# A change to a kernel

A Trainium2 kernel in raw Bass. Each change is traced through the code before it is run; then its result is given, and at the end why.

## The inputs

From the reference program:

~~~python
kernel_name = 'mk_adaln_ffn_d1_seqx_r2_032373'
_drawn_inputs = setup_inputs
def setup_inputs(seed: int=0):
    np.random.seed(seed)
    _w = jnp.asarray
    def _rec_inputs():
        import jax
        import jax.numpy as jnp
        _rk = jax.random.key(seed)
        x = -0.000125 + 0.9999 * jax.random.normal(jax.random.fold_in(_rk, 1), (2, 2048, 512), jnp.float32)
        _lenS = 2048 - jax.random.randint(jax.random.fold_in(_rk, 7), (2,), 0, max(1, 2048 // 4) + 1, jnp.int32)
        _lenS2 = 2048 - jax.random.randint(jax.random.fold_in(_rk, 8), (2,), 0, max(1, 2048 // 4) + 1, jnp.int32)
        cond_1024 = jax.random.uniform(jax.random.fold_in(_rk, 11), (2, 512), jnp.float32, 0.0, 0.999927)
        return (x, cond_1024)
    x, cond_1024 = _rec_inputs()
    def _L0_cond_setup():
        import jax, jax.numpy as jnp
        import numpy as np
        DT = 0.001
        key = jax.random.key(seed)
        k1, k2 = jax.random.split(key)
        inputs = jax.random.normal(k1, (16, 1024, 512), dtype=jnp.float32)
        initial_state = jax.random.uniform(k2, (16, 512), dtype=jnp.float32)
        return {'inputs': inputs, 'initial_state': initial_state}
    _L0_cond_all = _L0_cond_setup()
    _L0_cond_in = {k: v for k, v in _L0_cond_all.items() if k in ()}
    del _L0_cond_all
    def _L0_ffn_setup():
        import jax, jax.numpy as jnp
        import numpy as np
        B, S, D = (4, 1024, 512)
        N_EXPERTS, EXPERT_SIZE = (16, 128)
        WIDTH = N_EXPERTS * EXPERT_SIZE
        key = jax.random.key(seed)
        k_x, k_w1, k_w2, k_g = jax.random.split(key, 4)
        x = jax.random.normal(k_x, (B, S, D), dtype=jnp.float32)
        w1 = jax.random.normal(k_w1, (D, WIDTH), dtype=jnp.float32) / np.sqrt(D).astype(np.float32)
        b1 = jnp.zeros((WIDTH,), dtype=jnp.float32)
        w2 = jax.random.normal(k_w2, (WIDTH, D), dtype=jnp.float32) / np.sqrt(WIDTH).astype(np.float32)
        b2 = jnp.zeros((D,), dtype=jnp.float32)
        return {'x': x, 'w1': w1, 'b1': b1, 'w2': w2, 'b2': b2}
    _L0_ffn_all = _L0_ffn_setup()
    _L0_ffn_in = {k: v for k, v in _L0_ffn_all.items() if k in ('w1', 'b1', 'w2', 'b2')}
    del _L0_ffn_all
    return {'x': x, 'cond_1024': cond_1024, 'L0_ffn_w1': _L0_ffn_in['w1'], 'L0_ffn_b1': _L0_ffn_in['b1'], 'L0_ffn_w2': _L0_ffn_in['w2'], 'L0_ffn_b2': _L0_ffn_in['b2']}
def setup_inputs(seed=0):
    import zlib
    import numpy as np
    out = dict(_drawn_inputs(seed))
    spreads = {'L0_ffn_b1': (0.0, 0.8), 'L0_ffn_b2': (0.0, 0.8)}
    factors = {}
    for name, (base, spread) in spreads.items():
        noise = np.random.default_rng([zlib.crc32(name.encode()), seed]).standard_normal(out[name].shape)
        drawn = base * np.exp(spread * noise) if base else spread * noise
        out[name] = jnp.asarray(drawn.astype(out[name].dtype))
    for name, factor in factors.items():
        out[name] = (out[name] * factor).astype(out[name].dtype)
    return out
~~~

## The kernel

This version passes the check below. Parts that the changes do not touch are left out, as marked.

~~~python
from contextlib import ExitStack
import numpy as np
import concourse.bass as bass
from concourse import mybir
ALU = mybir.AluOpType
ACT = mybir.ActivationFunctionType
AXIS = mybir.AxisListType
F32 = mybir.dt.float32
BF16 = mybir.dt.bfloat16
I32 = mybir.dt.int32
P = 128
DT = 0.001
PER_DT = float(np.float32(1.0 / float(np.float32(DT))))
def spike_ffn(nc, x, x_turned, cond, cond_cols, w1, w_pairs, b1_cols, b2, out):
    B, S, D = x.shape
    F = w1.shape[1]
    BLK = S // P
    DC = D // P
    FC = F // P
    NE = B * DC
    ROWS = B * S
    XQ = 4
    TQ = BLK // XQ
    XH = 8
    TH = BLK // XH
    WQ = 4
    STRIP = 32
    STRIPS = P // STRIP
    BY_HAND = 8
    WARM = 8
    FAR = 4.0 * ROWS
    NEVER = 1.0e30
    assert BLK == 16 and D == 512 and B == 2 and F == 2048
    x_blk = x.rearrange("b (p t) d -> b p t d", t=BLK)
    out_blk = out.rearrange("b (p t) d -> b p t d", t=BLK)
    out_rows = out.rearrange("b s d -> (b s) d")
    x_rows = x.rearrange("b s d -> (b s) d")
    x_sixteen = x_turned.rearrange("b d (k t) -> (b d k) t", t=BLK)
    def piece(q):
        return slice(q * TQ, (q + 1) * TQ)
    with ExitStack() as ctx:
        def sb(name, shape, dt=F32):
            return ctx.enter_context(nc.sbuf_tensor(name, shape, dt))
        def sem(name):
            return ctx.enter_context(nc.semaphore(name))
        def psum(name):
            return ctx.enter_context(nc.psum_tensor(name, [P, 512], F32))
        x_sb = [sb(f"x_sb{b}", [P, BLK, D]) for b in range(B)]
        w_sb = sb("w_sb", [P, FC, 2, D])
        w1_sb = sb("w1_sb", [P, DC, F])
        total_two = [sb(f"total_two{b}", [P, TH, D]) for b in range(B)]
        total = [sb(f"total{b}", [P, D]) for b in range(B)]
        block_sum = sb("block_sum", [P, B, DC, P + 1])
        under = [sb(f"under{b}", [P, DC, P]) for b in range(B)]
        idle_part = sb("idle_part", [P, D])
        idle_base = sb("idle_base", [P, D])
        idle_row = sb("idle_row", [P, D])
        b2_row = sb("b2_row", [P, D])
        block_hot = [sb(f"block_hot{b}", [P, DC, P], BF16) for b in range(B)]
        block_hot_t = [sb(f"block_hot_t{b}", [P, DC, P], BF16) for b in range(B)]
        token_under = sb("token_under", [P, NE, BLK + 1], BF16)
        token_hot = sb("token_hot", [P, NE, BLK], BF16)
        many = sb("many", [P, BLK])
        many_run = [sb(f"many_run{b}", [P, BLK], BF16) for b in range(B)]
        grid = [sb(f"grid{b}", [P, 2 * BLK], BF16) for b in range(B)]
        member_run = [sb(f"member_run{b}", [P, DC], BF16) for b in range(B)]
        place_hot = [sb(f"place_hot{b}", [P, DC, P], BF16) for b in range(B)]
        facts_high = sb("facts_high", [P, NE, 3], BF16)
        facts_low = sb("facts_low", [P, NE, 3], BF16)
        w1_at = [sb(f"w1_at{b}", [P, 1], I32) for b in range(B)]
        place_fact = [sb(f"place_fact{b}", [P, 2]) for b in range(B)]
        place_slot = [sb(f"place_slot{b}", [P, P]) for b in range(B)]
        spk_t = sb("spk_t", [P, DC, P])
        ident = sb("ident", [P, P])
        ident_b = sb("ident_b", [P, P], BF16)
        ones_b = sb("ones_b", [P, P], BF16)
        upper_b = sb("upper_b", [P, P], BF16)
        up_to = sb("up_to", [P, P])
        ones = sb("ones", [P, P])
        token_keep = sb("token_keep", [P, DC * BLK], BF16)
        b1_col = sb("b1_col", [P, FC])
        relu_b1 = sb("relu_b1", [P, FC])
        minus_relu_b1 = sb("minus_relu_b1", [P, FC])
        start_c = sb("start_c", [P, NE])
        goal = sb("goal", [P, 2, NE])
# ... lines 86 to 129 left out
        w2_sb = w_sb[:, :, 1, :]
        hidden = [w_sb[:, m // 4, 0, m % 4 * P:(m % 4 + 1) * P] for m in range(FC)]
        table_row = [w_sb[:, 4 + c, 0, :] for c in range(DC)]
        new_row = w_sb[:, 8, 0, :]
        again = x_sb[0]
        own_x = again[:, 0, :]
        own_run = again[:, 1, :]
# ... lines 137 to 172 left out
        ps_checks = ps_table[DC - 1]
        x_in = [[sem(f"x_in{b}_{h}") for h in range(XH)] for b in range(B)]
        w_in = [sem(f"w_in{m}") for m in range(FC)]
        w2_first_in = sem("w2_first_in")
        w1_in = sem("w1_in")
        w1_got = [sem(f"w1_got{b}") for b in range(B)]
        start_in = sem("start_in")
        b1_in = sem("b1_in")
        b2_in = sem("b2_in")
        const_ready = sem("const_ready")
        ones_ready = sem("ones_ready")
        pool_step = sem("pool_step")
        dve_step = sem("dve_step")
        act_step = sem("act_step")
        scaled_ready = sem("scaled_ready")
        b1_ready = sem("b1_ready")
        relu_b1_ready = sem("relu_b1_ready")
        first_columns_ready = sem("first_columns_ready")
        table_hidden_ready = sem("table_hidden_ready")
        table_summed = sem("table_summed")
        table_rows_ready = sem("table_rows_ready")
        totals_ready = sem("totals_ready")
        totals_summed = sem("totals_summed")
        blocks_compared = sem("blocks_compared")
        sums_ready = sem("sums_ready")
        idle_part_cleared = sem("idle_part_cleared")
        b2_first_in = sem("b2_first_in")
        idle_part_ready = sem("idle_part_ready")
        sixteen_listed = sem("sixteen_listed")
        sixteen_got = [sem(f"sixteen_got{b}") for b in range(B)]
        token_ready = sem("token_ready")
        blocks_picked = sem("blocks_picked")
        blocks_turned = sem("blocks_turned")
        blocks_copied = sem("blocks_copied")
        tokens_counted = sem("tokens_counted")
        general_run = sem("general_run")
        general_before = sem("general_before")
        general_numbered = sem("general_numbered")
        given_back = sem("given_back")
        members_counted = sem("members_counted")
        members_before = sem("members_before")
        places_ready = sem("places_ready")
        places_summed = sem("places_summed")
        places_listed = sem("places_listed")
        slots_placed = sem("slots_placed")
        rows_summed = sem("rows_summed")
        rows_copied = sem("rows_copied")
        singles_listed = sem("singles_listed")
        general_listed = sem("general_listed")
        general_got = sem("general_got")
        odd_ready = sem("odd_ready")
        checks_summed = sem("checks_summed")
        redo_ready = sem("redo_ready")
        strip_first_ready = sem("strip_first_ready")
        strips_summed = sem("strips_summed")
        strips_copied = sem("strips_copied")
        idle_summed = sem("idle_summed")
        idle_copied = sem("idle_copied")
        idle_added = [[sem(f"idle_added{b}_{q}") for q in range(XQ)] for b in range(B)]
        idle_stored = [sem(f"idle_stored{b}") for b in range(B)]
        hidden_summed = sem("hidden_summed")
        hidden_ready = sem("hidden_ready")
        out_summed = sem("out_summed")
        row_ready = sem("row_ready")
        singles_scattered = sem("singles_scattered")
        general_scattered = sem("general_scattered")
        again_init_in = sem("again_init_in")
        again_turned = sem("again_turned")
        again_at_ready = sem("again_at_ready")
        again_got = sem("again_got")
        again_spk_ready = sem("again_spk_ready")
        again_spk_turned = sem("again_spk_turned")
        again_spk_copied = sem("again_spk_copied")
        again_hidden_summed = sem("again_hidden_summed")
        again_hidden_ready = sem("again_hidden_ready")
        again_out_summed = sem("again_out_summed")
        again_row_ready = sem("again_row_ready")
        again_scattered = sem("again_scattered")
        passed = sem("passed")
        loop_step = sem("loop_step")
        def over(ap, n):
            return ap.rearrange("p (t o) -> p t o", o=1).to_broadcast([P, ap.shape[1], n])
        def along(ap, m):
            return ap.rearrange("p (o k) -> p o k", o=1).to_broadcast([P, m, ap.shape[1]])
        def own(b):
            return slice(b * DC, (b + 1) * DC)
        def redo_count(eng):
            return eng.value_load(redo_i[0:1, 0:1], min_val=1, max_val=BLK + 1)
        block = ctx.enter_context(nc.Block())
        @block.sync
        def _(sp):
            def load_pair(m):
                sp.dma_start(w_sb[:, m, :, :], w_pairs[m * P:(m + 1) * P, :, :]).then_inc(w_in[m], 16)
            def load_x(h):
                b, half = h // XH, h % XH
                tokens = slice(half * TH, (half + 1) * TH)
                sp.dma_start(x_sb[b][:, tokens, :], x_blk[b, :, tokens, :]).then_inc(x_in[b][half], 16)
            sp.dma_start(w_sb[:, 0, 0, :], w_pairs[0:P, 0, :]).then_inc(w_in[0], 16)
            sp.dma_start(w_sb[:, 0, 1, :], w_pairs[0:P, 1, :]).then_inc(w2_first_in, 16)
            load_pair(1)
            sp.dma_start(start_c[:, :], cond_cols).then_inc(start_in, 16)
            load_x(0)
            load_pair(2)
            load_x(1)
            for m in range(3, 8):
                load_pair(m)
                load_x(2 * m - 4)
                if m < 7:
                    load_x(2 * m - 3)
            load_pair(8)
            load_x(11)
            load_x(12)
            load_pair(9)
            load_x(13)
            load_pair(10)
            load_x(14)
            load_x(15)
            for m in range(11, FC):
                load_pair(m)
            sp.dma_start(b2_row[:, :], b2.rearrange("(o d) -> o d", o=1).to_broadcast([P, D])).then_inc(b2_in, 16)
            def store_idle(b, q):
                sp.wait_ge(idle_added[b][q], 1)
                sp.dma_start(out_blk[b, :, piece(q), :], x_sb[b][:, piece(q), :]).then_inc(idle_stored[b], 16)
            for b, q in ((0, 0), (0, 2), (0, 3), (0, 1), (1, 0), (1, 1), (1, 2), (1, 3)):
                store_idle(b, q)
            for b in range(B):
                sp.wait_ge(idle_stored[b], 16 * XQ)
            sp.wait_ge(singles_scattered, 16 * NE)
            sp.wait_ge(general_scattered, 16)
        @block.gpsimd
        def _(pool):
            steps = [0]
            def chain(ins):
                steps[0] += 1
                ins.then_inc(pool_step, 1)
                pool.wait_ge(pool_step, steps[0])
            chain(pool.memset(ones[:, :], 1.0))
            pool.sem_inc(ones_ready, 1)
            chain(pool.memset(ident[:, :], 0.0))
            chain(pool.memset(ident_b[:, :], 0.0))
            chain(pool.memset(ones_b[:, :], 1.0))
            pool.iota(part_i[:, :], pattern=[[1, 1]], base=0, channel_multiplier=1).then_inc(const_ready, 1)
            pool.iota(name_i[:, :], pattern=[[1, P + 1]], base=0, channel_multiplier=0).then_inc(const_ready, 1)
            pool.iota(sixteen_i[:, :], pattern=[[P * P, NE]], base=0, channel_multiplier=P).then_inc(const_ready, 1)
            pool.affine_select(out=up_to[:, :], in_=ones[:, :], compare_op=ALU.is_ge, fill=0.0, base=0,
                               pattern=[[1, P]], channel_multiplier=-1).then_inc(const_ready, 1)
            pool.wait_ge(first_columns_ready, 1)
            pool.affine_select(out=ident[:, :], in_=ident[:, :], compare_op=ALU.not_equal, fill=1.0, base=0,
                               pattern=[[-1, P]], channel_multiplier=1).then_inc(const_ready, 1)
            pool.affine_select(out=ident_b[:, :], in_=ident_b[:, :], compare_op=ALU.not_equal, fill=1.0, base=0,
                               pattern=[[-1, P]], channel_multiplier=1).then_inc(const_ready, 1)
            pool.affine_select(out=upper_b[:, :], in_=ones_b[:, :], compare_op=ALU.is_gt, fill=0.0, base=0,
                               pattern=[[1, P]], channel_multiplier=-1).then_inc(const_ready, 1)
            last_row = pool.to_reg(ROWS - 1)
            def get_sixteens(b):
                pool.wait_ge(sixteen_listed, b + 1)
                for c in range(DC):
                    col = b * DC + c
                    pool.indirect_dma_start(out=rates[:, col, :], out_offset=None, in_=x_sixteen,
                                            in_offset=bass.IndirectOffsetOnAxis(ap=sixteen_at[:, col:col + 1], axis=0)
                                            ).then_inc(sixteen_got[b], 16)
            def get_w1(b):
                pool.wait_ge(places_listed, b + 1)
                pool.indirect_dma_start(out=w1_got_rows[b], out_offset=None, in_=w1,
                                        in_offset=bass.IndirectOffsetOnAxis(ap=w1_at[b][:, :], axis=0)
                                        ).then_inc(w1_got[b], 16)
            def add_row(to, row):
                pool.indirect_dma_start(out=out_rows, out_offset=bass.IndirectOffsetOnAxis(ap=to, axis=0),
                                        in_=row, in_offset=None, bounds_check=last_row, oob_is_err=False,
                                        compute_op=ALU.add).then_inc(singles_scattered, 16)
            def add_idle(b, begin, end):
                for t in range(begin, end):
                    chain(pool.tensor_tensor(x_sb[b][:, t, :], x_sb[b][:, t, :], idle_row[:, :], ALU.add))
                    if t % TQ == TQ - 1:
                        pool.sem_inc(idle_added[b][t // TQ], 1)
            get_sixteens(0)
            get_sixteens(1)
            get_w1(0)
            pool.wait_ge(idle_copied, 1)
            add_idle(0, 0, 5)
            get_w1(1)
            add_idle(0, 5, 8)
            pool.wait_ge(singles_listed, 1)
            for b in range(B):
                if b == 1:
                    pool.wait_ge(general_listed, 1)
                    pool.indirect_dma_start(out=general_x[:, :], out_offset=None, in_=x_rows,
                                            in_offset=bass.IndirectOffsetOnAxis(ap=from_general[:, :], axis=0)
                                            ).then_inc(general_got, 16)
                pool.wait_ge(idle_stored[b], 16 * XQ)
                for c in range(DC):
                    col = b * DC + c
                    pool.wait_ge(table_rows_ready, c + 1)
                    add_row(to_single[:, col:col + 1], table_row[c])
            pool.wait_ge(redo_ready, 1)
            redo = redo_count(pool)
            pool.wait_ge(row_ready, 1)
            pool.indirect_dma_start(out=out_rows, out_offset=bass.IndirectOffsetOnAxis(ap=to_general[:, :], axis=0),
                                    in_=new_row, in_offset=None, bounds_check=last_row, oob_is_err=False
                                    ).then_inc(general_scattered, 16)
            with pool.If(redo > 1):
                pool.wait_ge(singles_scattered, 16 * NE)
                pool.wait_ge(general_scattered, 16)
                pool.dma_start(w1_sb[:, :, :], w1.rearrange("(c p) f -> p c f", p=P)).then_inc(w1_in, 16)
                pool.dma_start(own_init, cond.rearrange("(o b) d -> o b d", o=1).to_broadcast([P, B, D])).then_inc(
                    again_init_in, 16)
                for b in range(B):
                    with pool.Fori(1, redo) as tile:
                        pool.wait_ge(again_at_ready, tile + b * BLK)
                        pool.sem_inc(passed, 1)
                        pool.indirect_dma_start(out=own_x, out_offset=None, in_=x_rows,
                                                in_offset=bass.IndirectOffsetOnAxis(ap=own_at_i[:, :], axis=0)
                                                ).then_inc(again_got, 16)
                        pool.wait_ge(again_row_ready, tile + b * BLK)
                        pool.sem_inc(passed, 1)
                        pool.indirect_dma_start(out=out_rows,
                                                out_offset=bass.IndirectOffsetOnAxis(ap=own_at_i[:, :], axis=0),
                                                in_=own_row, in_offset=None, bounds_check=last_row,
                                                oob_is_err=False).then_inc(again_scattered, 16)
                        pool.wait_ge(again_scattered, tile * 16 + b * BLK * 16)
                        pool.sem_inc(passed, 1)
                    pool.sem_inc(passed, 1)
                pool.sem_inc(passed, 1)
        @block.scalar
        def _(act):
            steps = [0]
            def chain(ins):
                steps[0] += 1
                ins.then_inc(act_step, 1)
                act.wait_ge(act_step, steps[0])
            act.dma_start(b1_col[:, :], b1_cols).then_inc(b1_in, 16)
            def table_chunk(m, part):
                act.wait_ge(w_in[m], 16)
                weights = table_hidden[:, m, part]
                chain(act.activation(weights, weights, ACT.Relu, bias=b1_col[:, m:m + 1], scale=PER_DT))
                act.activation(weights, weights, ACT.Identity, bias=minus_relu_b1[:, m:m + 1]).then_inc(table_hidden_ready, 1)
            def copy_blocks(b):
                act.wait_ge(blocks_turned, b + 1)
                act.activation(block_hot_t[b][:, :, :], ps_small[:, :].rearrange("p (c k) -> p c k", c=DC),
                               ACT.Copy).then_inc(blocks_copied, 1)
            def copy_sums(b):
                act.wait_ge(blocks_compared, b + 1)
                act.activation(block_sum[:, b, :, 1:P + 1], ps_turn[:, :].rearrange("p (c k) -> p c k", c=DC),
                               ACT.Copy).then_inc(sums_ready, 1)
            act.wait_ge(idle_part_cleared, 1)
# ... lines 418 to 423 left out
            for half in range(2):
                table_chunk(1, slice(half * 2 * P, (half + 1) * 2 * P))
            for m in range(2, FC):
                table_chunk(m, slice(0, D))
                if m == 6:
# ... lines 429 to 433 left out
                if m == 13:
# ... lines 435 to 437 left out
                    act.wait_ge(idle_summed, 1)
                    act.activation(idle_row[:, :], ps_idle[:, :], ACT.Copy).then_inc(idle_copied, 1)
            def relu_hidden(m, summed, count, ready):
                act.wait_ge(summed, count)
                act.activation(hidden[m], ps_hidden[m % 2][:, 0:P], ACT.Relu,
                               bias=b1_col[:, m:m + 1], scale=PER_DT).then_inc(ready, 1)
            act.wait_ge(table_summed, FC)
            act.activation(table_row[0], ps_table[0][:, :], ACT.Copy).then_inc(table_rows_ready, 1)
            for m in range(FC):
                relu_hidden(m, hidden_summed, m + 1, hidden_ready)
                if 1 <= m < DC:
# ... lines 449 to 451 left out
            with act.If(redo > 1):
                for b in range(B):
                    with act.Fori(1, redo) as tile:
                        act.wait_ge(again_spk_turned, tile + b * BLK)
                        act.activation(spk_t[:, :, :], ps_small[:, :].rearrange("p (c k) -> p c k", c=DC),
                                       ACT.Copy).then_inc(again_spk_copied, 1)
                        for m in range(FC):
                            relu_hidden(m, again_hidden_summed, tile * FC + (b * BLK * FC - FC + m + 1),
                                        again_hidden_ready)
                    act.sem_inc(passed, 1)
# ... lines 462 to 464 left out
        def _(dve):
            steps = [0]
            def chain(ins):
                steps[0] += 1
                ins.then_inc(dve_step, 1)
                dve.wait_ge(dve_step, steps[0])
# ... lines 471 to 484 left out
            def first_columns():
                dve.wait_ge(b1_in, 16)
                dve.tensor_scalar(minus_relu_b1[:, :], b1_col[:, :], -1.0, 0.0, ALU.mult, ALU.min).then_inc(b1_ready, 1)
                dve.wait_ge(w_in[0], 16)
                weights = table_hidden[:, 0, 0:P]
                chain(dve.tensor_scalar(weights, weights, PER_DT, b1_col[:, 0:1], ALU.mult, ALU.add))
                dve.wait_ge(b1_ready, 1)
                dve.tensor_scalar(weights, weights, 0.0, minus_relu_b1[:, 0:1], ALU.max, ALU.add).then_inc(
                    first_columns_ready, 1)
            def idle_by_hand(m):
                if m == 0:
                    dve.wait_ge(relu_b1_ready, 1)
                    dve.wait_ge(b2_first_in, 16)
                dve.wait_ge(w_in[m] if m > 0 else w2_first_in, 16)
                step = dve.scalar_tensor_tensor(out=idle_part[:, :], in0=w2_sb[:, m, :], scalar=relu_b1[:, m:m + 1],
                                                in1=idle_part[:, :], op0=ALU.mult, op1=ALU.add)
                if m < BY_HAND - 1:
                    chain(step)
                else:
                    step.then_inc(idle_part_ready, 1)
            def rise_levels():
                dve.wait_ge(start_in, 16)
                chain(dve.tensor_copy(start_t[:, :, :], along(start_c[:, :], 2)))
                chain(dve.tensor_tensor(below[:, :, :], start_t[:, :, :], goal[:, :, :], ALU.subtract))
                chain(dve.tensor_tensor(below[:, :, :], below[:, :, :], half_ulp[:, :, :], ALU.add))
# ... lines 510 to 520 left out
            def names():
                dve.wait_ge(const_ready, 3)
                chain(dve.tensor_copy(name_f[:, :], name_i[:, :]))
                chain(dve.tensor_copy(facts_low[:, :, 0:1].rearrange("p e o -> p (e o)"), part_i[:, :].to_broadcast([P, NE])))
                chain(dve.tensor_copy(sixteen_f[:, :], sixteen_i[:, :]))
                chain(dve.tensor_scalar(strip_i[:, :], part_i[:, :], STRIP - 1, None, ALU.bitwise_and))
                dve.tensor_scalar(strip_first[:, :], strip_i[:, :], 0.0, None, ALU.is_equal).then_inc(strip_first_ready, 1)
            def block_totals(b, begin, end):
                for h in range(begin, end):
                    dve.wait_ge(x_in[b][h], 16)
                    tokens = x_sb[b][:, h * TH:(h + 1) * TH, :]
                    if h == 0:
                        chain(dve.tensor_scalar(total_two[b][:, :, :], tokens, 0.0, None, ALU.max))
                    else:
                        chain(dve.scalar_tensor_tensor(out=total_two[b][:, :, :], in0=tokens, scalar=0.0,
                                                       in1=total_two[b][:, :, :], op0=ALU.max, op1=ALU.add))
# ... lines 537 to 539 left out
            def find_blocks(b):
                mine = own(b)
                dve.wait_ge(totals_summed, b + 1)
                chain(dve.tensor_tensor(under[b][:, :, :], ps_turn[:, :].rearrange("p (c k) -> p c k", c=DC),
                                        over(theta_sum[:, 0, mine], P), ALU.is_lt))
                dve.sem_inc(blocks_compared, 1)
                chain(dve.tensor_reduce(blocks_under[:, mine], under[b][:, :, :], AXIS.X, ALU.add))
                dve.scalar_tensor_tensor(out=sixteen_at[:, mine], in0=blocks_under[:, mine], scalar=float(P - 1),
                                         in1=sixteen_f[:, mine], op0=ALU.min, op1=ALU.add).then_inc(sixteen_listed, 1)
            def find_sums(b):
                mine = own(b)
                dve.wait_ge(sums_ready, b + 1)
                chain(dve.scalar_tensor_tensor(out=under[b][:, :, :], in0=under[b][:, :, :], scalar=DT,
                                               in1=block_sum[:, b, :, 1:P + 1], op0=ALU.mult, op1=ALU.mult))
                chain(dve.tensor_reduce(sum_at[:, mine], under[b][:, :, :], AXIS.X, ALU.max))
            def pick_blocks(b):
                dve.tensor_tensor(block_hot[b][:, :, :], over(blocks_under[:, own(b)], P), along(block_name, DC),
                                  ALU.is_equal).then_inc(blocks_picked, 1)
                chain(dve.tensor_scalar(facts_high[:, own(b), 2:3].rearrange("p e o -> p (e o)"), blocks_under[:, own(b)],
                                        float(BLK), float(b * S), ALU.mult, ALU.add))
            def find_tokens(b):
                mine = own(b)
                if b == B - 1:
                    dve.wait_ge(blocks_copied, B)
                dve.wait_ge(sixteen_got[b], 16 * DC)
                chain(dve.tensor_scalar(rate_home[b], rates[:, mine, :], 0.0, DT, ALU.max, ALU.mult))
                chain(dve.tensor_tensor_scan(climb_home[b].rearrange("p e t -> p (e t)"), token_keep[:, :],
                                             rate_home[b].rearrange("p e t -> p (e t)"), 0.0, ALU.mult, ALU.add))
                chain(dve.tensor_tensor(climb_home[b], climb_home[b], over(sum_at[:, mine], BLK), ALU.add))
                chain(dve.tensor_tensor(token_under[:, mine, 1:BLK], climb_home[b][:, :, 0:BLK - 1],
                                        over(theta[:, 0, mine], BLK - 1), ALU.is_lt))
                if b == 0:
                    chain(dve.tensor_tensor(token_hot[:, mine, :], token_under[:, mine, 0:BLK],
                                            token_under[:, mine, 1:BLK + 1], ALU.subtract))
                else:
                    chain(dve.tensor_tensor(under_home[b], climb_home[b][:, :, 0:BLK - 1], over(theta[:, 0, mine], BLK - 1),
                                            ALU.is_lt))
                    chain(dve.tensor_scalar(token_hot[:, mine, 0:1], under_home[b][:, :, 0:1], -1.0, 1.0, ALU.mult, ALU.add))
                    chain(dve.tensor_tensor(token_hot[:, mine, 1:BLK], under_home[b], token_under[:, mine, 2:BLK + 1],
                                            ALU.subtract))
                dve.sem_inc(token_ready, 1)
            def find_general(b):
                dve.wait_ge(tokens_counted, b + 1)
                chain(dve.tensor_scalar(many_home[b], ps_counts[b], 1.5, None, ALU.is_gt))
                chain(dve.tensor_tensor_scan(many_run[b][:, :], ones[:, 0:BLK], many_home[b], 0.0, ALU.mult, ALU.add))
                chain(dve.tensor_copy(grid[b][:, BLK:2 * BLK], ps_counts[b]))
                dve.sem_inc(general_run, 1)
            def number_general(b):
                dve.wait_ge(general_before, b + 1)
                chain(dve.scalar_tensor_tensor(out=grid[b][:, 0:BLK], in0=many_run[b][:, :], scalar=ps_before[b],
                                               in1=many_home[b], op0=ALU.add, op1=ALU.mult))
                dve.sem_inc(general_numbered, 1)
            def find_slots(b):
                mine = own(b)
                dve.wait_ge(given_back, b + 1)
                chain(dve.tensor_tensor(slot_home[b], ps_back[:, mine, 0:BLK], token_hot[:, mine, :], ALU.mult))
                with nc.allow_low_precision(reason="whole numbers that the type holds"):
                    chain(dve.tensor_reduce(facts_high[:, mine, 1:2].rearrange("p e o -> p (e o)"), slot_home[b],
                                            AXIS.X, ALU.add))
            def count_members(b):
                mine = own(b)
                chain(dve.tensor_scalar(member_home[b], facts_high[:, mine, 1:2].rearrange("p e o -> p (e o)"), 0.5, None,
                                        ALU.is_gt))
                chain(dve.tensor_tensor_scan(member_run[b][:, :], ones[:, 0:DC], member_home[b], 0.0, ALU.mult, ALU.add))
                dve.sem_inc(members_counted, 1)
                with nc.allow_low_precision(reason="whole numbers that the type holds"):
                    chain(dve.tensor_reduce(facts_low[:, mine, 2:3].rearrange("p e o -> p (e o)"),
                                            token_under[:, mine, 1:BLK], AXIS.X, ALU.add))
            def place_members(b):
                mine = own(b)
                dve.wait_ge(members_before, b + 1)
                chain(dve.scalar_tensor_tensor(out=place_home[b], in0=member_run[b][:, :], scalar=ps_members[b],
                                               in1=member_home[b], op0=ALU.add, op1=ALU.mult))
                chain(dve.tensor_tensor(place_hot[b][:, :, :], over(place_home[b], P), along(slot_name, DC), ALU.is_equal))
                dve.sem_inc(places_ready, 1)
            def list_places(b):
                dve.wait_ge(places_summed, b + 1)
                dve.tensor_copy(w1_at[b][:, :], ps_places[b][:, 0:1]).then_inc(places_listed, 1)
                dve.tensor_copy(place_fact[b][:, 1:2], ps_places[b][:, 2:3])
                dve.tensor_scalar(place_slot[b][:, :], slot_name, ps_places[b][:, 1:2], None, ALU.is_equal).then_inc(
                    slots_placed, 1)
            def list_singles():
                chain(dve.tensor_tensor(count_part[:, :, :], ps_back[:, :, BLK:2 * BLK], token_hot[:, :, :], ALU.mult))
                chain(dve.tensor_reduce(met[:, :], count_part[:, :, :], AXIS.X, ALU.add))
                chain(dve.tensor_tensor(row_at[:, :], facts_high[:, :, 2:3].rearrange("p e o -> p (e o)"),
                                        facts_low[:, :, 2:3].rearrange("p e o -> p (e o)"), ALU.add))
                chain(dve.tensor_scalar(not_single[:, :], met[:, :], 1.0, FAR, ALU.not_equal, ALU.mult))
                dve.tensor_tensor(to_single[:, :], row_at[:, :], not_single[:, :], ALU.add).then_inc(singles_listed, 1)
            def find_odd():
                dve.tensor_tensor(over_two[:, :].rearrange("p (b c) -> p b c", b=B), block_sum[:, :, :, P],
                                  theta_sum[:, 1, :].rearrange("p (b c) -> p b c", b=B), ALU.is_ge)
                chain(dve.tensor_scalar(under_zero[:, :], start_c[:, :], 0.0, float(2 * P), ALU.is_lt, ALU.mult))
                chain(dve.scalar_tensor_tensor(out=over_two[:, :], in0=over_two[:, :], scalar=float(2 * P), in1=under_zero[:, :],
                                               op0=ALU.mult, op1=ALU.add))
                chain(dve.tensor_reduce(checks[:, 3:4], over_two[:, :], AXIS.X, ALU.add))
            def count_crowd():
                chain(dve.tensor_tensor(checks[:, 0:1], many_run[0][:, BLK - 1:BLK], many_run[1][:, BLK - 1:BLK], ALU.add))
                for b in range(B):
                    chain(dve.tensor_copy(checks[:, b + 1:b + 2], member_run[b][:, DC - 1:DC]))
                dve.sem_inc(odd_ready, 1)
            def copy_rows():
                dve.wait_ge(rows_summed, 1)
                chain(dve.tensor_copy(slot_sums[:, :], ps_rows))
                dve.sem_inc(rows_copied, 1)
            def list_general():
                chain(dve.tensor_scalar(slot_count[:, :], slot_sums[:, 0:1], 1.0, None, ALU.max))
                chain(dve.reciprocal(slot_count[:, :], slot_count[:, :]))
                chain(dve.tensor_scalar(slot_row[:, :], slot_sums[:, 1:2], slot_count[:, 0:1], None, ALU.mult))
                chain(dve.tensor_scalar(none_far[:, :], slot_sums[:, 0:1], 0.5, FAR, ALU.is_lt, ALU.mult))
                dve.tensor_copy(from_general[:, :], slot_row[:, :])
                dve.tensor_tensor(to_general[:, :], slot_row[:, :], none_far[:, :], ALU.add).then_inc(general_listed, 1)
            def judge():
                dve.wait_ge(checks_summed, 1)
                chain(dve.tensor_scalar(crowd[:, :], ps_checks[:, 0:4], P + 0.5, float(BLK), ALU.is_gt, ALU.mult))
                chain(dve.tensor_reduce(redo_f[:, :], crowd[:, :], AXIS.X, ALU.max))
                dve.tensor_scalar(redo_i[:, :], redo_f[:, :], 1.0, None, ALU.add).then_inc(redo_ready, 1)
            def add_idle(b, begin, end):
                dve.wait_ge(idle_copied, 1)
                tokens = x_sb[b][:, begin:end, :]
                last = dve.tensor_tensor(tokens, tokens, along(ps_idle[:, :], end - begin), ALU.add)
                if end % TQ == 0:
                    last.then_inc(idle_added[b][end // TQ - 1], 1)
                else:
                    chain(last)
            first_columns()
            idle_by_hand(0)
            idle_by_hand(1)
            rise_levels()
            names()
            block_totals(0, 0, 2)
            idle_by_hand(2)
            block_totals(0, 2, 4)
            idle_by_hand(3)
            block_totals(0, 4, 6)
            idle_by_hand(4)
            block_totals(0, 6, XH)
            idle_by_hand(5)
            block_totals(1, 0, 1)
            find_blocks(0)
            pick_blocks(0)
            idle_by_hand(6)
            block_totals(1, 1, 3)
            idle_by_hand(7)
            block_totals(1, 3, 5)
            find_sums(0)
            block_totals(1, 5, 6)
            block_totals(1, 6, XH)
            find_tokens(0)
            find_blocks(1)
            find_general(0)
            pick_blocks(1)
            number_general(0)
            find_sums(1)
            find_slots(0)
            count_members(0)
            find_odd()
            place_members(0)
            list_places(0)
            find_tokens(1)
            add_idle(0, 8, 9)
            find_general(1)
            number_general(1)
            add_idle(0, 9, 10)
            find_slots(1)
            count_members(1)
            place_members(1)
            list_places(1)
            add_idle(0, 10, 12)
            add_idle(0, 12, 16)
            copy_rows()
            list_singles()
            list_general()
            for q in range(XQ):
                add_idle(1, q * TQ, (q + 1) * TQ)
            count_crowd()
            judge()
            dve.wait_ge(general_got, 16)
            dve.wait_ge(b2_in, 16)
            chain(dve.tensor_tensor(general_x[:, :], general_x[:, :], b2_row[:, :], ALU.add))
            dve.wait_ge(out_summed, 1)
            dve.tensor_tensor(new_row, ps_out[:, :], general_x[:, :], ALU.add).then_inc(row_ready, 1)
            def loop_chain(ins):
                ins.then_inc(loop_step, 1)
                dve.wait_ge(loop_step, 1)
                dve.sem_clear(loop_step)
            def round_down(to, sums):
                loop_chain(dve.tensor_copy(own_near, sums))
                loop_chain(dve.tensor_tensor(to, own_near, sums, ALU.is_gt))
                loop_chain(dve.tensor_tensor(to, own_near, to, ALU.subtract))
            def again_spikes(b, tile):
                dve.sem_inc(again_at_ready, 1)
                dve.wait_ge(again_got, tile * 16 + b * BLK * 16)
                loop_chain(dve.tensor_scalar(own_rate, own_x, 0.0, DT, ALU.max, ALU.mult))
                loop_chain(dve.tensor_tensor(own_run, own_run, own_rate, ALU.add))
                loop_chain(dve.tensor_tensor(own_rate, own_run, own_before, ALU.add))
                loop_chain(dve.tensor_tensor(own_rate, own_rate, own_init[:, b, :], ALU.add))
                round_down(own_floor, own_rate)
                loop_chain(dve.tensor_tensor(own_floor, own_floor, end_floor, ALU.min))
                loop_chain(dve.tensor_tensor(own_rate, end_floor, own_floor, ALU.subtract))
                loop_chain(dve.scalar_tensor_tensor(out=own_floor, in0=own_rate, scalar=is_last[:, 0:1], in1=own_floor,
                                                    op0=ALU.mult, op1=ALU.add))
                loop_chain(dve.tensor_tensor(own_spk, own_floor, old_floor, ALU.subtract))
                dve.sem_inc(again_spk_ready, 1)
                loop_chain(dve.tensor_copy(old_floor, own_floor))
                loop_chain(dve.tensor_scalar(own_token[:, :], own_token[:, :], 1.0, None, ALU.add))
                loop_chain(dve.tensor_scalar(is_last[:, :], own_token[:, :], BLK - 1.0, None, ALU.is_equal))
                dve.wait_ge(again_out_summed, tile + b * BLK)
                loop_chain(dve.tensor_tensor(own_row, ps_out[:, :], b2_row[:, :], ALU.add))
                loop_chain(dve.tensor_tensor(own_row, own_row, own_x, ALU.add))
                dve.sem_inc(again_row_ready, 1)
                dve.wait_ge(again_scattered, tile * 16 + b * BLK * 16)
                loop_chain(dve.tensor_scalar(own_at[:, :], own_at[:, :], 1.0, None, ALU.add))
                loop_chain(dve.tensor_copy(own_at_i[:, :], own_at[:, :]))
            dve.wait_ge(redo_ready, 1)
            redo = redo_count(dve)
            for b in range(B):
                dve.wait_ge(idle_stored[b], 16 * XQ)
            with dve.If(redo > 1):
                dve.wait_ge(again_init_in, 16)
                for b in range(B):
                    dve.wait_ge(again_turned, b + 1)
                    loop_chain(dve.tensor_scalar(own_before, ps_turn[:, :], DT, None, ALU.mult))
                    loop_chain(dve.tensor_scalar(own_after, ps_met[:, :], DT, None, ALU.mult))
                    loop_chain(dve.tensor_tensor(own_rate, own_before, own_init[:, b, :], ALU.add))
                    round_down(old_floor, own_rate)
                    loop_chain(dve.tensor_tensor(own_rate, own_after, own_init[:, b, :], ALU.add))
                    round_down(end_floor, own_rate)
                    loop_chain(dve.memset(own_run, 0.0))
                    loop_chain(dve.memset(own_token[:, :], 0.0))
                    loop_chain(dve.memset(is_last[:, :], 0.0))
                    loop_chain(dve.tensor_scalar(own_at[:, :], part_i[:, :], float(BLK), float(b * S), ALU.mult, ALU.add))
                    loop_chain(dve.tensor_copy(own_at_i[:, :], own_at[:, :]))
                    with dve.Fori(1, redo) as tile:
                        again_spikes(b, tile)
                    dve.sem_inc(passed, 1)
                dve.sem_inc(passed, 1)
            dve.sem_inc(passed, 1)
        @block.tensor
        def _(pe):
            def parts_ready(m, end):
                if m == 0:
                    return end - 1
                return DC - 1 + (end + 1) // 2 if m == 1 else DC + m
            def table_part(m, begin, end):
                if m == 0 and end == 1:
                    pe.wait_ge(first_columns_ready, 1)
                else:
                    pe.wait_ge(table_hidden_ready, parts_ready(m, end))
                if m == 0:
                    pe.wait_ge(w2_first_in, 16)
                for c in range(begin, end):
                    last = pe.matmul(ps_table[c][:, :], table_hidden[:, m, c * P:(c + 1) * P], w2_sb[:, m, :],
                                     start=(m == 0), stop=(m == FC - 1))
                if end == DC:
                    last.then_inc(table_summed, 1)
            def table_chunk(m):
                table_part(m, 0, DC)
            def add_strips(begin, end):
                pe.wait_ge(relu_b1_ready, 1)
                for k in range(begin, end):
                    m = BY_HAND + k
                    strip = slice(k % STRIPS * STRIP, (k % STRIPS + 1) * STRIP)
                    if m < FC:
                        pe.wait_ge(w_in[m], 16)
                        pe.matmul(ps_idle[strip, :], relu_b1[:, m:m + 1].to_broadcast([P, STRIP]), w2_sb[:, m, :],
                                  start=(k < STRIPS), stop=(m > FC - STRIPS))
                    else:
                        pe.wait_ge(idle_part_ready, 1)
                        pe.matmul(ps_idle[strip, :], ones[:, 0:STRIP], idle_part[:, :],
                                  start=False, stop=True).then_inc(strips_summed, 1)
            def join_strips():
                pe.wait_ge(strips_copied, 1)
                pe.wait_ge(strip_first_ready, 1)
                pe.matmul(ps_idle[:, :], strip_first[:, 0:1].to_broadcast([P, P]), idle_base[:, :],
                          start=True, stop=True).then_inc(idle_summed, 1)
            def sum_totals(b):
                pe.wait_ge(totals_ready, b + 1)
                if b > 0:
                    pe.wait_ge(sums_ready, b)
                else:
                    pe.wait_ge(const_ready, 4)
                for c in range(DC):
# ... lines 822 to 824 left out
            def turn_blocks(b):
                pe.wait_ge(blocks_picked, b + 1)
                if b == 0:
                    pe.wait_ge(const_ready, 6)
                else:
                    pe.wait_ge(blocks_copied, b)
                for c in range(DC):
                    last = pe.matmul(ps_small[:, c * P:(c + 1) * P], block_hot[b][:, c, :], ident_b[:, :], start=True, stop=True)
                last.then_inc(blocks_turned, 1)
            def count_tokens(b):
                pe.wait_ge(token_ready, b + 1)
                for c in range(DC):
                    last = pe.matmul(ps_counts[b], block_hot[b][:, c, :], token_hot[:, b * DC + c, :],
                                     start=(c == 0), stop=(c == DC - 1))
                last.then_inc(tokens_counted, 1)
            def count_before(b):
                pe.wait_ge(general_run, b + 1)
                pe.wait_ge(const_ready, 7)
                last = pe.matmul(ps_before[b], upper_b[:, :], many_run[b][:, BLK - 1:BLK], start=True, stop=(b == 0))
                if b > 0:
                    last = pe.matmul(ps_before[b], ones_b[:, :], many_run[0][:, BLK - 1:BLK], start=False, stop=True)
                last.then_inc(general_before, 1)
            def give_back(b):
                pe.wait_ge(general_numbered, b + 1)
                pe.wait_ge(blocks_copied, b + 1)
                for c in range(DC):
                    last = pe.matmul(ps_back[:, b * DC + c, :], block_hot_t[b][:, c, :], grid[b][:, :], start=True, stop=True)
                last.then_inc(given_back, 1)
            def count_members(b):
                pe.wait_ge(members_counted, b + 1)
                pe.wait_ge(sums_ready, B)
                pe.matmul(ps_members[b], upper_b[:, :], member_run[b][:, DC - 1:DC], start=True, stop=True).then_inc(
                    members_before, 1)
            def sum_places(b):
                pe.wait_ge(places_ready, b + 1)
                for facts in (facts_high, facts_low):
                    for c in range(DC):
                        last = pe.matmul(ps_places[b], place_hot[b][:, c, :], facts[:, b * DC + c, :],
                                         start=(facts is facts_high and c == 0), stop=(facts is facts_low and c == DC - 1))
                last.then_inc(places_summed, 1)
            def sum_rows():
                pe.wait_ge(slots_placed, B)
                for b in range(B):
                    last = pe.matmul(ps_rows, place_slot[b][:, :], place_fact[b][:, :], start=(b == 0), stop=(b == B - 1))
                last.then_inc(rows_summed, 1)
            def general_first(m):
                if m >= 2:
                    pe.wait_ge(hidden_ready, m - 1)
                for b in range(B):
                    last = pe.matmul(ps_hidden[m % 2][:, 0:P], w1_got_rows[b][:, m * P:(m + 1) * P], place_slot[b][:, :],
                                     start=(b == 0), stop=(b == B - 1))
                last.then_inc(hidden_summed, 1)
            def general_second(m):
                if m == 0:
                    pe.wait_ge(table_rows_ready, 1)
                pe.wait_ge(hidden_ready, m + 1)
                last = pe.matmul(ps_out[:, :], hidden[m], w2_sb[:, m, :], start=(m == 0), stop=(m == FC - 1))
                if m == FC - 1:
                    last.then_inc(out_summed, 1)
            def sum_checks():
                pe.wait_ge(odd_ready, 1)
                pe.wait_ge(table_rows_ready, DC)
                pe.matmul(ps_checks[:, 0:4], ones[:, :], checks[:, :], start=True, stop=True).then_inc(checks_summed, 1)
            def first_layer(ready, base):
                for m in range(FC):
                    if m >= 2:
                        pe.wait_ge(ready, base + m - 1)
                    for c in range(DC):
                        last = pe.matmul(ps_hidden[m % 2][:, 0:P], w1_sb[:, c, m * P:(m + 1) * P],
                                         spk_t[:, c, :], start=(c == 0), stop=(c == DC - 1))
                    yield last
            def second_layer(ready, base):
                for m in range(FC):
                    pe.wait_ge(ready, base + m + 1)
                    last = pe.matmul(ps_out[:, :], hidden[m], w2_sb[:, m, :], start=(m == 0), stop=(m == FC - 1))
                return last
            pe.wait_ge(ones_ready, 1)
# ... lines 902 to 920 left out
            count_before(0)
            add_strips(STRIPS, FC - BY_HAND + 1)
            give_back(0)
            turn_blocks(1)
# ... lines 925 to 949 left out
            general_first(1)
            for m in range(FC):
                general_second(m)
                if m + 2 < FC:
                    general_first(m + 2)
                if m == 10:
# ... lines 956 to 958 left out
            with pe.If(redo > 1):
                pe.wait_ge(row_ready, 1)
                pe.wait_ge(w1_in, 16)
                for b in range(B):
# ... lines 963 to 967 left out
                    with pe.Fori(1, redo) as tile:
# ... lines 969 to 972 left out
                        pe.wait_ge(again_spk_copied, tile + b * BLK)
                        base = tile * FC + (b * BLK * FC - FC)
                        for last in first_layer(again_hidden_ready, base):
                            last.then_inc(again_hidden_summed, 1)
# ... lines 977 to 980 left out
def kernel(**inputs):
# ... lines 982 to 986 left out
    B, S, D = x.shape
# ... lines 988 to 998 left out
    for name, value in layouts.items():
        a = np.ascontiguousarray(value)
        arrays[f"in_{name}"] = a
        args.append(nc.dram_tensor(f"in_{name}", a.shape, mybir.dt.from_np(a.dtype), kind="ExternalInput").ap())
    out = nc.dram_tensor("out", (B, S, D), mybir.dt.float32, kind="ExternalOutput").ap()
# ... lines 1004 to 1007 left out
~~~

## The check

Each version is built for the chip and then run in the instruction-level simulator with its race detector on. The run must end, and the outputs must be finite and agree with the reference within bounds. A version can fail by a data race, a semaphore race, a deadlock, NaN or inf, wrong values, a read of memory that it has not written, or a refusal by the build. The simulator fills memory that was never written with NaN and refuses most reads of bytes that still belong to an earlier tile.

## Change 1, to the kernel above

~~~diff
--- before.py
+++ after.py
@@ -26,6 +26,7 @@
     WQ = 4
     STRIP = 32
     STRIPS = P // STRIP
+    RAW = (1, 2)
     BY_HAND = 8
     WARM = 8
     FAR = 4.0 * ROWS
@@ -228,6 +229,8 @@
         strips_copied = sem("strips_copied")
         idle_summed = sem("idle_summed")
         idle_copied = sem("idle_copied")
+        raw_stored = sem("raw_stored")
+        raw_added = sem("raw_added")
         idle_added = [[sem(f"idle_added{b}_{q}") for q in range(XQ)] for b in range(B)]
         idle_stored = [sem(f"idle_stored{b}") for b in range(B)]
         hidden_summed = sem("hidden_summed")
@@ -293,10 +296,16 @@
             def store_idle(b, q):
                 sp.wait_ge(idle_added[b][q], 1)
                 sp.dma_start(out_blk[b, :, piece(q), :], x_sb[b][:, piece(q), :]).then_inc(idle_stored[b], 16)
-            for b, q in ((0, 0), (0, 2), (0, 3), (0, 1), (1, 0), (1, 1), (1, 2), (1, 3)):
+            sp.wait_ge(w_in[FC - 1], 16)
+            for q in RAW:
+                for h in range(q * TQ // TH, (q + 1) * TQ // TH):
+                    sp.wait_ge(x_in[0][h], 16)
+                sp.dma_start(out_blk[0, :, piece(q), :], x_sb[0][:, piece(q), :]).then_inc(raw_stored, 16)
+            for b, q in ((0, 0), (0, 3), (1, 0), (1, 1), (1, 2), (1, 3)):
                 store_idle(b, q)
             for b in range(B):
-                sp.wait_ge(idle_stored[b], 16 * XQ)
+                sp.wait_ge(idle_stored[b], 16 * (XQ if b else XQ - len(RAW)))
+            sp.wait_ge(raw_added, 16 * len(RAW))
             sp.wait_ge(singles_scattered, 16 * NE)
             sp.wait_ge(general_scattered, 16)
         @block.gpsimd
@@ -347,11 +356,14 @@
                         pool.sem_inc(idle_added[b][t // TQ], 1)
             get_sixteens(0)
             get_sixteens(1)
+            pool.wait_ge(idle_copied, 1)
+            pool.wait_ge(raw_stored, 16 * len(RAW))
+            for q in RAW:
+                pool.dma_start(out_blk[0, :, piece(q), :], along(idle_row[:, :], TQ), accum_op=ALU.add
+                               ).then_inc(raw_added, 16)
             get_w1(0)
-            pool.wait_ge(idle_copied, 1)
-            add_idle(0, 0, 5)
+            add_idle(0, 0, TQ)
             get_w1(1)
-            add_idle(0, 5, 8)
             pool.wait_ge(singles_listed, 1)
             for b in range(B):
                 if b == 1:
@@ -359,7 +371,8 @@
                     pool.indirect_dma_start(out=general_x[:, :], out_offset=None, in_=x_rows,
                                             in_offset=bass.IndirectOffsetOnAxis(ap=from_general[:, :], axis=0)
                                             ).then_inc(general_got, 16)
-                pool.wait_ge(idle_stored[b], 16 * XQ)
+                pool.wait_ge(idle_stored[b], 16 * (XQ if b else XQ - len(RAW)))
+                pool.wait_ge(raw_added, 16 * len(RAW))
                 for c in range(DC):
                     col = b * DC + c
                     pool.wait_ge(table_rows_ready, c + 1)
@@ -696,16 +709,15 @@
             place_members(0)
             list_places(0)
             find_tokens(1)
-            add_idle(0, 8, 9)
+            add_idle(0, 12, 13)
             find_general(1)
             number_general(1)
-            add_idle(0, 9, 10)
+            add_idle(0, 13, 14)
             find_slots(1)
             count_members(1)
             place_members(1)
             list_places(1)
-            add_idle(0, 10, 12)
-            add_idle(0, 12, 16)
+            add_idle(0, 14, 16)
             copy_rows()
             list_singles()
             list_general()
~~~

### Trace

1. The diff, hunk by hunk.
- Constants: `RAW = (1, 2)`.
- Semaphores: `raw_stored` and `raw_added` are new.
- SP: waits `w_in[15]` and x_in, stores pieces 1 and 2 of `x_sb[0]` untouched to `out_blk[0]`, counting on `raw_stored`. `store_idle` loses (0,2) and (0,1). The closing wait on `idle_stored[0]` becomes 16*2, and a wait for `raw_added` of 32 is added.
- Pool, early: after `get_sixteens(1)` it waits `idle_copied` and `raw_stored`, then issues two accumulating DMAs from a broadcast `idle_row` into `out_blk[0]`. `get_w1(0)` comes after these, and `add_idle` covers tokens 0 to 3 only.
- Pool, late: the wait before the scatters becomes 32 for b=0 and 64 for b=1, plus `raw_added` of 32.
- DVE: `add_idle(0, ...)` now covers 12:13, 13:14 and 14:16 in place of 8:16.

2. Raw stores. For q=1, `range(q * TQ // TH, (q + 1) * TQ // TH)` with TQ=4, TH=2 gives h=2,3, which is tokens 4 to 7. For q=2 it gives h=4,5, tokens 8 to 11. Each `x_in[0][h]` gets a full 16 from its one load, so the bytes have landed. Does anyone write tokens 4 to 11 of `x_sb[0]` while the store reads them? Pool's `add_idle(0, 0, TQ)` writes 0 to 3. The DVE calls write 12 to 15. `block_totals` reads them into `total_two`, as far as its printed part goes. The `again` aliases of tokens 0 and 1 are written under `redo > 1`. No printed writer outside that branch overlaps.

3. SP wait `sp.wait_ge(w_in[FC - 1], 16)`. The load of pair 15 is issued earlier on the same queue by the loop `range(11, FC)`, and it waits on nothing. It reaches 16 by itself.

4. The accumulating DMAs. Destination `out_blk[0, :, piece(q), :]` is [128, 4, 512]; source `along(idle_row[:, :], TQ)` is [128, 4, 512] with step 0 in the middle dimension. The Trainium skill, under DMA rules, says that a source may repeat while the destination must name each element once; it does here. It also ties accumulation to the gpsimd queue, where it is issued. Dtypes are F32 on both sides, so there is no cast. `idle_row` is written by ACT's copy, whose `then_inc(idle_copied, 1)` precedes Pool's wait. The read-modify-write needs the raw bytes in DRAM: `raw_stored` reaches 32 only when both stores have delivered all 16 increments. The two accumulates touch pieces 1 and 2, which are disjoint.

5. Are scatters ordered after the accumulates? `pool.wait_ge(raw_added, 16 * len(RAW))` is 32, with two increments of 16, so both are complete. `add_row` and the general scatter come later on Pool. `idle_stored[0]` at 32 means both remaining stores have landed. For b=1, four stores give 64. This is ordered.

6. Sums of `idle_added`. Batch 0, q=0: Pool chains t=0..3 and at t=3 does `sem_inc(idle_added[0][0], 1)`. q=3: DVE ends 13 and 14 give `end % TQ` of 1 and 2, so they chain; end 16 increments `idle_added[0][3]`. q=1 and q=2 get no increment, and SP no longer waits for them. SP does (0,0), (0,3), then four for batch 1, whose increments come from the DVE loop `for q in range(XQ)`. Every SP wait here has a producer.

7. Does the later `get_w1(0)` close a cycle? Pool now waits for `idle_copied` first. That comes from ACT at m==13 after `idle_summed`, from `join_strips` on PE. A PE wait on `w1_got[0]` placed before `join_strips` would make a cycle, but the PE order around lines 902 to 920 and 925 to 949 is left out. In the printed code, `general_first` uses both `w1_got_rows`, and `get_w1(1)` stood behind `idle_copied` already. Nothing printed shows a cycle, so this stays undecided and carries no weight. `raw_stored` depends on loads and SP only.

8. Every remaining waiter on `idle_stored`, since its total changed. Increments of `idle_stored[0]` come only from `store_idle(0, q)`: before, q=0,2,3,1, total 64; after, q=0 and q=3, total 32. The raw stores count on `raw_stored`, not here. The waiters:
- SP close: `16 * (XQ if b else XQ - len(RAW))`, which is 32 for b=0. Met.
- Pool before scatters: the same expression. Met.
- DVE, after `redo = redo_count(dve)`: `for b in range(B): dve.wait_ge(idle_stored[b], 16 * XQ)`. No hunk touches it. For b=0 it asks for 64.

9. Is that DVE wait unconditional? It stands after `dve.wait_ge(redo_ready, 1)` and before `with dve.If(redo > 1)`, outside the branch, so every run meets it whatever the redo value. Could another increment lift `idle_stored[0]` past 32? The two batch 0 stores add 16 each; the batch 1 stores use `idle_stored[1]`; the accumulates use `raw_added`. No printed line adds more. The value stops at 32 and the wait for 64 never passes.

10. Does the run reach that line cleanly? DVE first issues the last `row_ready` increment, after `general_got` and `out_summed`. Pool reaches the general gather after `singles_listed` and `general_listed`, both set by DVE before that point. The other engines can finish their printed work, so output may be complete while DVE still waits. The block cannot end with DVE stuck in its stream.

11. Other candidates are weaker. A race on DRAM between raw store, accumulate and scatter is closed by the full counts of steps 4 and 5. Semaphore counting on `raw_stored` and `raw_added` waits for the whole total only, so no partial value is read. The accumulating DMA is the riskiest new access and is closed by the `raw_stored` wait of 32. The certain fault is the unchanged DVE wait of 64 against a total of 32, met on every schedule. The forecast is a hang at the DVE's wait on `idle_stored[0]`.

Verdict before the run: it deadlocks (chance of passing: 3 in 100).

### Result

The version deadlocked.

~~~text
DeadlockException: Deadlock detected!
simulate(): machine quiescent with 5 timeline(s) still parked — deadlock:
  The program has branches, so an instruction said to be still to come may never run.
  Core 0: DVE is stuck at I-919 (EventSemaphore, just before kernel.py:773): idle_stored0 (Sem199) is 32 and must be >= 64. Everything found on this core that adds to it has run; SP I-97 (DMACopy, kernel.py:298) is the last in program order.
  Core 0: SP is stuck at I-1822 (EventSemaphore): barrier_Pool_Activation_PE_DVE_SP_release (Sem97) is 0 and must be >= 1. PL I-1825 (EventSemaphore) would add 4, but comes 1 instruction after I-1824, where PL is stuck.
  Core 0: PL is stuck at I-1824 (EventSemaphore): barrier_Pool_Activation_PE_DVE_SP_gather (Sem96) is 3 and must be >= 4. DVE I-1819 (Drain) would add 1, but comes 154 instructions after I-919, where DVE is stuck.
  Core 0: ACT is stuck at I-1816 (EventSemaphore): barrier_Pool_Activation_PE_DVE_SP_release (Sem97) is 0 and must be >= 1. PL I-1825 (EventSemaphore) would add 4, but comes 1 instruction after I-1824, where PL is stuck.
  Core 0: PE is stuck at I-1818 (EventSemaphore): barrier_Pool_Activation_PE_DVE_SP_release (Sem97) is 0 and must be >= 1. PL I-1825 (EventSemaphore) would add 4, but comes 1 instruction after I-1824, where PL is stuck.
~~~

## Trying a fix

Steps 8 and 9 of the trace found this fault. The message's `idle_stored0`, at 32 and awaited at 64, is the `idle_stored[0]` of the DVE's unchanged `16 * XQ`. The four barrier waits only follow from it. The repair gives this waiter the SP and Pool count.

~~~diff
--- before.py
+++ after.py
@@ -766,5 +766,5 @@
             redo = redo_count(dve)
             for b in range(B):
-                dve.wait_ge(idle_stored[b], 16 * XQ)
+                dve.wait_ge(idle_stored[b], 16 * (XQ if b else XQ - len(RAW)))
             with dve.If(redo > 1):
                 dve.wait_ge(again_init_in, 16)
~~~

The wait asks for 32 in batch 0 and 64 in batch 1, the full totals, so it passes and counts no partial set. The raw stores' reads no longer count there, but Pool waits for `raw_stored` and `raw_added` before the gather behind `general_got`, which the DVE awaits first. The other engines already stood at the final barrier. What remains is a race report or a wrong value from the accumulating DMAs, which the hang could have hidden; that risk is small. Chance of passing: 91 in 100.

The patched version passed the check.

The run confirms the cause: with the DVE asking for 32 in batch 0 every wait that the run met passed, and the check found no race or wrong value behind the hang; the patched version was not run on a chip. The patch cures the fault, adds no order and gives up no part of the change. The raw stores and accumulating DMAs stay ordered before the DVE's branch through Pool's waits and `general_got`. The printed code shows no other place to mend.

## Why change 1 failed

The rule is plain arithmetic from the code: a wait above the sum of all increments never passes. Before the change, four `store_idle` calls for batch 0 gave exactly the `16 * XQ` that every waiter asked for. A chip would hang as well; the Trainium skill on debugging hangs names an unsatisfiable semaphore wait as a cause of hangs (not run).

The trace in hindsight. The forecast was right, and steps 8 and 9 decided it. Step 7 met left-out PE lines and left its doubt open; the message settles it, since Pool, PE and SP all reached the closing barrier, so moving `get_w1(0)` made no cycle. The barrier also settles that the waits on `raw_stored` and `raw_added` passed. The patched version keeps the accumulating DMAs, so their ordering, closed in steps 4 and 5, stood in the simulator; that says nothing of a chip.

To carry over. When a change moves some DMAs from one semaphore to another, recount the old semaphore's total and compare it with every wait on it on every engine, including waits that no hunk touches and that guard a rarely taken branch from outside it.
